# A change to a kernel

A Trainium2 kernel in raw Bass. Each change is traced through the code before it is run; then its result is given, and at the end why.

## The inputs

The reference program's inputs, by name, type and shape:

~~~text
dense_ctx: float32 [512, 16]
ids: int32 [512, 39]
tbl_0: float32 [125000, 16]
tbl_1: float32 [1000, 16]
tbl_2: float32 [1250, 16]
tbl_3: float32 [12500, 16]
tbl_4: float32 [1250, 16]
tbl_5: float32 [1000, 16]
tbl_6: float32 [125000, 16]
tbl_7: float32 [1250, 16]
tbl_8: float32 [1000, 16]
tbl_9: float32 [1000, 16]
tbl_10: float32 [1000, 16]
tbl_11: float32 [12500, 16]
tbl_12: float32 [125000, 16]
tbl_13: float32 [12500, 16]
tbl_14: float32 [1250, 16]
tbl_15: float32 [125000, 16]
tbl_16: float32 [12500, 16]
tbl_17: float32 [1250, 16]
tbl_18: float32 [1250, 16]
tbl_19: float32 [125000, 16]
tbl_20: float32 [1250, 16]
tbl_21: float32 [1250, 16]
tbl_22: float32 [12500, 16]
tbl_23: float32 [1000, 16]
tbl_24: float32 [12500, 16]
tbl_25: float32 [125000, 16]
tbl_26: float32 [1250, 16]
tbl_27: float32 [125000, 16]
tbl_28: float32 [12500, 16]
tbl_29: float32 [125000, 16]
tbl_30: float32 [125000, 16]
tbl_31: float32 [1250, 16]
tbl_32: float32 [1000, 16]
tbl_33: float32 [125000, 16]
tbl_34: float32 [1000, 16]
tbl_35: float32 [125000, 16]
tbl_36: float32 [12500, 16]
tbl_37: float32 [1250, 16]
tbl_38: float32 [12500, 16]
W_top1: float32 [272, 512]
b_top1: float32 [512]
W_top2: float32 [512, 256]
b_top2: float32 [256]
W_top3: float32 [256, 1]
L0_rec_W0: float32 [1521, 128]
L0_rec_W1: float32 [4992, 128]
~~~

## The kernel

This version passes the check below. Parts that the changes do not touch are left out, as marked.

~~~python
from contextlib import ExitStack
import concourse.bass as bass
import concourse.mybir as mybir
import numpy as np
F = 39
D = 16
B = 512
O = 128
P = 128
TILES = B // P
PARTS = 3
R = PARTS * F
PAIRS = F * (F + 1) // 2
PT = 7
REST_T = PT - 1
REST_LO = slice(64, 64 + F)
SELECTS = 3
BASES = ((0, 5, 10, 13, 20), (0, 14, 3, 16, 21), (0, 8, 12, 14, 17))
CHAIN = (1, 3, 0, 2, 4)
LEAD = 2
CH = 512
CB = CH // D
CPT = P // CB
CHUNKS = TILES * CPT
SUBS = CH // P
SB = P // D
GW = F + 1
STEPS = CHUNKS * PT
SPT = CPT * PT
LAG = 5
B_RING = 2
DIRECT = [[1, 3, 5], [], [], []]
WHOLE = 3
Z_LAG = 2
Z_RING = 6
F_RING = 3
RING = LAG + 2
assert RING == PT
LOOK_P = 125
LOOK_CUT = 112
LOOK_MAX = 1250
LOOKS = [19, 19, 8, 8]
LOOK_SPLIT = 9
HALF_B = 5
IDS_GROUP = 4
CUTS = [[19, 34], [26, 33], [22, 31], [22, 31]]
FREE_FIRST = 8
WARM = (6, 4, 4, 2, 2)
PACED_FROM = 40
PACE = (1, 1)
W1_PIECES = 3
COPY_XI = PT - 1 + LAG
TURN_XI = COPY_XI + 2
G_AT = [TURN_XI + 2, TURN_XI + 5]
GPC = len(G_AT)
GS = SUBS // GPC
HB = SB // 2
FILL_A = 4
FILL_B = 3
EMBED_AT = [10, SPT + 2]
SPLIT_AT = [[], [8, 14, 19], [9, 16, 22], [9, 16, 22]]
LINE_AT = [[1, 2, 3], [10, 16, 21], [11, 18, 24], [11, 18, 24]]
X_AT = [[], [21, 22], [23, 24], [23, 24]]
A_AT = [0, 24, 25, 25]
B_AT = [0, 25, 26, 26]
S2_AT = SPT - PT + G_AT[-1] + 1
S2_STEPS = [SPT - 2] * (TILES - 2) + [16]
TOP_AT = [64, 92, 113, 120, 121]
MLP_AT = STEPS + LAG
ZS_AT = [112, 114]
HID1, HID2, DC = 512, 256, 16
H1T, H2T = HID1 // P, HID2 // P
CTX_CHUNK = 6
CTX_AT = 9 * PT
CTX_ROWS = 96
XJ = 2
LAST = MLP_AT + 2 * (H1T + H2T)
def direct(s):
    return s % PT in DIRECT[s // (CPT * PT)]
SPLITS = [sum(not direct(q) for q in range(s)) for s in range(STEPS)]
DIRECT_STEPS = [s for s in range(STEPS) if direct(s)]
def chunk_at(s, offset):
    i, rest = divmod(s - offset, PT)
    return i if rest == 0 and 0 <= i < CHUNKS else None
def build(nc, ids, row_numbers, small_tables, tables, order, dense_t, w0_pair, w0_mirror, w1,
          wt1, bt1, wt2, bt2, wt3, select, ident16, ident32, lines, out):
    f32, bf16, f32r, i32, u8 = mybir.dt.float32, mybir.dt.bfloat16, mybir.dt.float32r, mybir.dt.int32, mybir.dt.uint8
    ACT, ALU = mybir.ActivationFunctionType, mybir.AluOpType
    rows_of = [tables[f].shape[0] for f in order]
    small = sum(n <= LOOK_MAX for n in rows_of)
    blocks_of = [n // LOOK_P for n in rows_of[:small]]
    classes = []
    for n in range(small):
        if classes and blocks_of[n] == blocks_of[classes[-1][0]]:
            classes[-1] = (classes[-1][0], n + 1)
        else:
            classes.append((n, n + 1))
    class_blocks = [blocks_of[lo] for lo, hi in classes]
    assert LOOKS[0] == LOOKS[1] == small and max(LOOKS[2:]) <= min(LOOK_SPLIT, classes[0][1])
    look_banks = [(0, LOOK_SPLIT), (LOOK_SPLIT, small)]
# ... lines 101 to 104 left out
    groups = [list(zip([0] + cuts, cuts + [F])) for cuts in CUTS]
# ... lines 106 to 115 left out
    split_no = {}
    for bt in range(TILES):
# ... lines 118 to 120 left out
    with ctx:
        def sb(name, shape, dt=f32):
            return ctx.enter_context(nc.sbuf_tensor(name, shape, dt))
        def bank(name):
            return ctx.enter_context(nc.psum_tensor(name, [P, 512], f32))
        def sem(name):
            return ctx.enter_context(nc.semaphore(name))
        ids_sb = sb("ids_sb", [P, TILES, F], i32)
        feat = sb("feat", [P, 2, F * D])
        feat_mem = feat[:, :, :].rearrange("p s c -> p (s c)")
        feat_top = feat_mem.bitcast(bf16).rearrange("p (s m d h) -> p s m d h", s=2, d=D, h=2)
        feat_bytes = feat_mem.bitcast(u8).rearrange("p (s c w) -> p s c w", s=2, w=4)
        rest = sb("rest", [P, F * D])
        rest_top = rest[:, :].bitcast(bf16).rearrange("p (m d h) -> p m d h", d=D, h=2)
        parts = sb("parts", [P, D, PARTS, F], bf16)
        ctx_whole = sb("ctx_whole", [CTX_ROWS, 2, B])
        xs = sb("xs", [R, 2, P, D], bf16)
        factors = sb("factors", [P, F_RING, 2, CH])
        sel = sb("sel", [R, SELECTS + 2, P], bf16)
        id16 = sb("id16", [P, P], bf16)
        id32 = sb("id32", [P, P])
        z = sb("z", [P, Z_RING, CH])
        z_hi = sb("z_hi", [P, RING, CH], f32r)
        z_lo = sb("z_lo", [P, RING, CH], f32r)
        w0p = sb("w0p", [P, PT, O])
        w0_hi = sb("w0_hi", [P, PT, O], f32r)
        w0_lo = sb("w0_lo", [P, PT, O], f32r)
        w0_rest = sb("w0_rest", [P, O], f32r)
        xi = sb("xi", [O, CH])
# ... lines 150 to 169 left out
        GATE = [0, 3 * P, B]
# ... lines 171 to 184 left out
        taken = {}
        def lodge(home, size):
            at = taken.get(home, 0)
            taken[home] = at + size
            assert at + size <= homes[home].shape[1]
            return homes[home][:, at:at + size]
        table, table_top, table_bytes = [], [], []
        for (lo, hi), c in zip(classes, class_blocks):
            mem = lodge("g", PARTS * (hi - lo) * c * D)[0:LOOK_P]
            table.append(mem.rearrange("p (k c) -> p k c", k=PARTS))
            table_bytes.append(mem[:, 0:(hi - lo) * c * D].bitcast(u8).rearrange("p (n m w) -> p w n m", w=4, n=hi - lo))
            table_top.append(mem.bitcast(bf16).rearrange("p (k n c d h) -> p k n c d h", k=PARTS, n=hi - lo, d=D, h=2))
        mem = lodge("g", 2 * TILES * F)
        ids_f = mem.rearrange("p (h c) -> p h c", h=2)
        ids_top = mem.bitcast(bf16).rearrange("p (h t f w) -> p h t f w", h=2, t=TILES, w=2)
        look_words = [len(ts) * (hi - lo) * P // 2 for ts, lo, hi in looks]
        ids16 = [lodge(home, words)[0:LOOK_P].bitcast(mybir.dt.int16).rearrange("p (t n b) -> p t n b", t=len(look[0]), b=P)
                 for home, words, look in zip(("g", "factors", "wt1"), look_words, looks)]
        one_hot_mem = [[lodge(home, look_words[k]) for home in names]
                       for k, names in enumerate((("z", "z", "wt2", "z"), ("w1", "w1", "w1", "factors")))]
        for words in look_words[2:]:
            one_hot_mem.append([homes[home][:, at:at + words] for home in ("z", "wt2")
                                for at in range(0, homes[home].shape[1] - words + 1, words)][:look_blocks[2]])
        match_ring = [len(mem) for mem in one_hot_mem]
        one_hot = [[mem[0:LOOK_P].bitcast(bf16).rearrange("p (t n b) -> p t n b", t=len(ts), b=P)
                    for mem in one_hot_mem[k]] for k, (ts, lo, hi) in enumerate(looks)]
        b_bank = [bank(f"b_bank{j}") for j in range(B_RING)]
        l1_bank = [bank(f"l1_bank{j}") for j in range(2)]
        turn_bank = bank("turn_bank")
        g_bank = ctx.enter_context(nc.psum_tensor("g_bank", [P, 2, 512], f32))
        g_banks = [g_bank[:, h, :] for h in range(2)]
        s2_bank = bank("s2_bank")
        turn_banks = [turn_bank[:], g_banks[1], l1_bank[1][:], b_bank[1][:]]
        ids_banks = [turn_bank[:], g_banks[1], g_banks[0], s2_bank[:]]
        looked_banks = [[b[:] for b in b_bank], [b[:] for b in l1_bank], [g_banks[0]], [s2_bank[:]]]
        ids_in = sem("ids_in")
        turner_in = sem("turner_in")
        numbers_in = sem("numbers_in")
        table_in = [sem(f"table_in{k}") for k in range(len(classes))]
        table_split = sem("table_split")
        ids_cast = sem("ids_cast")
        ids_rest = sem("ids_rest")
        ids_turned = sem("ids_turned")
        ids_taken = sem("ids_taken")
        matched = sem("matched")
        looked_up = sem("looked_up")
        embedded = sem("embedded")
        consts_in = sem("consts_in")
        w0_in = sem("w0_in")
        w1_in = sem("w1_in")
        mlp_in = sem("mlp_in")
# ... lines 236 to 242 left out
        rest2 = sem("rest2")
# ... lines 244 to 293 left out
        fill = {job: (k, n) for k, jobs in enumerate(fills) for n, job in enumerate(jobs)}
        def after(sems, *job):
            k, n = fill[job]
            return sems[k], n + 1
        def turn_bank_of(*job):
            return turn_banks[fill[job][0]]
        line_pieces = [sum(len(groups[b]) for b in range(t)) for t in range(TILES + 1)]
        MLP_MM = H1T + H2T + 1
        mlp_bank = [*b_bank, l1_bank[0], s2_bank, *b_bank]
        @block.gpsimd
        def _(pool):
            pool.wait_ge(ids_in, 16)
            sent = 0
            for bt in range(TILES):
                if bt >= 2:
                    pool.wait_ge(*after(turn_filled, "x", bt - 2, XJ - 1))
                    pool.wait_ge(lined, line_pieces[bt - 1])
                for k, (lo, hi) in enumerate(groups[bt]):
                    for n in range(max(lo, LOOKS[bt]), hi):
                        if bt == 0 and sent >= FREE_FIRST:
                            pool.wait_ge(looked_up, sent - FREE_FIRST + 1)
                        if bt and sent >= PACED_FROM:
                            pool.wait_ge(l1_used, (sent - PACED_FROM) * PACE[0] // PACE[1] + 1)
                        nc.gpsimd.indirect_dma_start(
                            feat[:, bt % 2, n * D:(n + 1) * D], None, tables[order[n]],
                            bass.IndirectOffsetOnAxis(ids_sb[:, bt, order[n]:order[n] + 1], 0)
                        ).then_inc(gathered[bt, k], 16)
                        sent += 1
        @block.sync
        def _(sp):
            def bring_table(k):
                for lo, hi in ((0, LOOK_CUT), (LOOK_CUT, LOOK_P)):
                    sp.dma_start(table[k][lo:hi, 0, :], small_tables[k][lo:hi, :]).then_inc(table_in[k], 16)
            sp.dma_start(ids_sb[:], ids).then_inc(ids_in, 16)
            sp.dma_start(id16[:], ident16).then_inc(turner_in, 16)
            sp.dma_start(numbers[:], row_numbers).then_inc(numbers_in, 16)
            bring_table(0)
            for k in range(1, len(classes)):
                bring_table(k)
            sp.dma_start(id32[:], ident32).then_inc(consts_in, 16)
            sp.dma_start(sel[:], select).then_inc(consts_in, 16)
            sp.dma_start(w0p[:], w0_pair.rearrange("t p o -> p t o")).then_inc(w0_in, 16)
            sp.dma_start(w0m, w0_mirror.rearrange("t p o -> p t o")).then_inc(w0_in, 16)
            def spread_lines(bt):
                sp.wait_ge(lined, line_pieces[bt + 1])
                sp.dma_start(lines[bt], line[:, bt % 2, :, :]).then_inc(line_out[bt], 16)
                sp.wait_ge(line_out[bt], 16)
                if bt >= 2:
                    sp.wait_ge(g_summed, CPT * GPC * (bt - 1))
                for b in range(SB):
                    sp.dma_start(diag[b * D:(b + 1) * D, bt % 2, :, b % HB, :],
                                 lines[bt, b::SB].rearrange("r d m -> d r m")).then_inc(diag_in[bt % 2], 16)
            sp.wait_ge(zeroed, 4)
            sp.wait_ge(ones_set, 1)
            for i in range(CHUNKS):
                if i:
                    sp.wait_ge(l1_used, PT * (i - 1) + 1)
                if i % CPT == 0:
                    spread_lines(i // CPT)
                if i == CTX_CHUNK:
                    sp.wait_ge(ctx_zeroed, 1)
                    for lo in range(0, CTX_ROWS, 32):
                        sp.dma_start(ctx_whole[lo:lo + DC, 0, :], dense_t).then_inc(ctx_in, 16)
                        sp.dma_start(ctx_whole[lo:lo + DC, 1, :], wt1[2 * P:2 * P + DC, :]).then_inc(ctx_in, 16)
                if i < W1_PIECES:
                    if i == 0:
                        sp.wait_ge(looked_up, first_match[-1])
                    m = slice(i * F // W1_PIECES, (i + 1) * F // W1_PIECES)
                    sp.dma_start(w1_sb[:, m, :], w1.rearrange("(m n) o -> n m o", n=O)[:, m, :]).then_inc(w1_in, 16)
                if i == W1_PIECES:
                    sp.dma_start(wt1_sb[:], wt1[0:2 * P, :].rearrange("(k p) h -> p k h", p=P)).then_inc(mlp_in, 16)
                    sp.dma_start(wt2_sb[:], wt2.rearrange("(k p) h -> p k h", p=P)).then_inc(mlp_in, 16)
                    sp.dma_start(wt3_sb[:], wt3).then_inc(mlp_in, 16)
                    sp.dma_start(bt1_sb[:], bt1).then_inc(mlp_in, 16)
                    sp.dma_start(bt2_sb[:], bt2).then_inc(mlp_in, 16)
            sp.wait_ge(y_copied, 2)
            sp.dma_start(out.rearrange("b o -> o b"), y_sb[:]).then_inc(y_out, 16)
            sp.wait_ge(y_out, 16)
        @block.scalar
        def _(act):
            def take_x(bt, k, first=0, signal=None):
                end = CB if signal else P
                act.wait_ge(*after(turn_filled, "x", bt, k))
                nc.scalar.activation(
                    xs[:, bt % 2, first:end, k * D // XJ:(k + 1) * D // XJ],
                    turn_bank_of("x", bt, k)[0:R, :].bitcast(bf16).rearrange("p (d b) -> p b d", b=P)[:, first:end, :],
                    ACT.Copy).then_inc(signal or turn_taken[fill["x", bt, k][0]], 1)
            def take_factor(name, i):
                act.wait_ge(*after(turn_filled, name, i, 0))
                if i >= F_RING:
                    act.wait_ge(product, PT * (i - F_RING + 1))
                k = fill[name, i, 0][0]
                nc.scalar.activation(factors[:, i % F_RING, "ab".index(name), :], turn_banks[k],
                                     ACT.Copy).then_inc(turn_taken[k], 1)
            def keep_line(bt, k):
                lo, hi = groups[bt][k]
                if bt >= 2:
                    act.wait_ge(line_out[bt - 2], 16)
                act.wait_ge(rest1, split_no[bt, k] + 1)
                nc.scalar.activation(line[:, bt % 2, :, lo:hi],
                                     feat[:, bt % 2, lo * D:hi * D].rearrange("p (m d) -> p d m", d=D),
                                     ACT.Copy).then_inc(lined, 1)
            def take_ids(job):
                t, j = ids_jobs[job]
                lo, hi = ids_groups[t][j]
                act.wait_ge(ids_turned, job + 1)
                k = next(k for k, look in enumerate(looks) if t in look[0] and look[1] <= lo < look[2])
                nc.scalar.activation(ids16[k][:, looks[k][0].index(t), lo - looks[k][1]:hi - looks[k][1], :],
                                     ids_banks[job % len(ids_banks)][0:LOOK_P, 0:(hi - lo) * P].rearrange(
                                         "p (n b) -> p n b", b=P),
                                     ACT.Copy).then_inc(ids_taken, 1)
            def split_table(k, first, end):
                act.wait_ge(table_in[k], 32)
                nc.scalar.activation(table_top[k][:, 1:PARTS, :, first:end, :, 1].rearrange("p k n c d -> p k n (c d)"),
                                     table_bytes[k][:, 0:2, :, first * D:end * D], ACT.Copy).then_inc(table_split, 1)
            def embed(t):
                if t < 2:
                    act.wait_ge(looked_up, first_match[2])
                    banks = look_banks
                else:
                    act.wait_ge(looked_up, first_match[-1])
                    banks = [(0, LOOKS[t])]
                    act.wait_ge(*after(turn_filled, "x", t - 2, XJ - 1))
                    act.wait_ge(lined, line_pieces[t - 1])
                for bank, (lo, hi) in enumerate(banks):
                    found = looked_banks[t][bank][:, 0:(hi - lo) * PARTS * D].rearrange("p (n k d) -> p n k d", k=PARTS, d=D)
                    nc.scalar.activation(feat_top[:, t % 2, lo:hi, :, 1], found[:, :, 0, :], ACT.Copy)
                    nc.scalar.activation(
                        feat_bytes[:, t % 2, lo * D:hi * D, 0:2].rearrange("p (n d) w -> p n w d", d=D),
                        found[:, :, 1:PARTS, :], ACT.Copy).then_inc(embedded, 1)
            def keep_top(bt, k):
                lo, hi = groups[bt][k]
                if lo < LOOKS[bt]:
                    act.wait_ge(embedded, embeds[bt])
                if hi > LOOKS[bt]:
                    act.wait_ge(gathered[bt, k], 16 * (hi - max(lo, LOOKS[bt])))
                if bt:
                    act.wait_ge(*after(turn_filled, "x", bt - 1, XJ - 1))
                nc.scalar.activation(parts[:, :, 0, lo:hi], feat_top[:, bt % 2, lo:hi, :, 1].rearrange("p m d -> p d m"),
                                     ACT.Copy).then_inc(kept, 1)
            def keep_next(bt, k):
                lo, hi = groups[bt][k]
                act.wait_ge(rest1, split_no[bt, k] + 1)
                nc.scalar.activation(parts[:, :, 1, lo:hi], rest_top[:, lo:hi, :, 1].rearrange("p m d -> p d m"),
                                     ACT.Copy).then_inc(kept, 1)
            act.wait_ge(ids_in, 16)
            nc.scalar.activation(ids_f[:, 0, :], ids_sb[:, :, :].rearrange("p t f -> p (t f)"),
                                 ACT.Copy).then_inc(ids_cast, 1)
            for job in range(ids_done[0]):
                take_ids(job)
            split_table(0, 0, class_blocks[0])
            for job in range(ids_done[0], ids_done[1]):
                take_ids(job)
            split_table(1, 0, HALF_B)
            split_table(1, HALF_B, class_blocks[1])
            for job in range(ids_done[1], len(ids_jobs)):
                take_ids(job)
            def zero_diag(i):
                for h in range(2):
                    r = slice(h * CPT * SUBS // 2, (h + 1) * CPT * SUBS // 2)
                    nc.scalar.activation(diag[:, i, r, :, :].rearrange("p r b m -> p r (b m)"),
                                         z1[:, 0:HB * GW].unsqueeze(1).broadcast_to([P, CPT * SUBS // 2, HB * GW]),
                                         ACT.Copy).then_inc(zeroed, 1)
            act.wait_ge(zero_src, 1)
            zero_diag(0)
            zero_diag(1)
            act.wait_ge(w0_summed, 1)
            nc.scalar.activation(w0_hi[:], w0p[:], ACT.Copy).then_inc(w0_rounded, 1)
            embed(0)
            keep_top(0, 0)
# ... lines 464 to 472 left out
            def round_z(s):
                if direct(s):
                    return
                at = SPLITS[s] % Z_RING
                act.wait_ge(product, s + 1)
                if s >= RING:
                    act.wait_ge(l1_used, s - RING + 1)
                nc.scalar.activation(z_hi[:, s % RING, :], z[:, at, :], ACT.Copy).then_inc(rounded, 1)
            def take_g(j):
                bt, n = divmod(j, CPT * GPC)
                act.wait_ge(g_summed, j + 1)
                if bt >= 2 and n == 0:
                    act.wait_ge(s2_done, bt - 1)
                    act.wait_ge(z_copied, 2 * (bt - 1))
                to = g[:, bt % 2, :, n * GS * SB:(n + 1) * GS * SB]
                nc.scalar.activation(to.rearrange("p m (k q) -> p m k q", k=2),
                                     g_bank[:, :, 0:GS * HB * GW].rearrange("p k (q m) -> p m k q", m=GW),
                                     ACT.Copy).then_inc(g_copied, 1)
            def take_xi(i):
                act.wait_ge(l1_used, PT * (i + 1))
                if i:
                    act.wait_ge(xi_turned, i)
                nc.scalar.activation(xi[:], l1_bank[i % 2][:], ACT.Copy).then_inc(xi_copied, 1)
            def take_xit(i):
                act.wait_ge(xi_turned, i + 1)
                if i >= 2:
                    act.wait_ge(g_summed, GPC * (i - 1))
                nc.scalar.activation(xit[:, i % 2, :], l1_bank[i % 2][:], ACT.Copy).then_inc(xit_copied, 1)
            def relu(m, k):
                lo, hi = GATE[m:m + 2]
                if m == 0 and k == 0:
                    act.wait_ge(mlp_in, 16 * 5)
                    act.wait_ge(s2_done, TILES - 1)
                act.wait_ge(mlp_mm, MLP_MM * m + k + 1)
                h, bias, j = (h1, bt1_sb, k) if k < H1T else (h2, bt2_sb, k - H1T)
                nc.scalar.activation(h[:, j, lo:hi], mlp_bank[k][:, 0:hi - lo], ACT.Relu,
                                     bias=bias[:, j:j + 1]).then_inc(mlp_act, 1)
            for s in range(LAST):
# ... lines 511 to 560 left out
                if s >= MLP_AT and (s - MLP_AT) % 2 == 0 and (s - MLP_AT) // 2 < H1T + H2T:
# ... lines 562 to 565 left out
                    if k < H1T:
                        act.wait_ge(mlp_act, k + 1)
                        nc.scalar.activation(h1_hi[k], h1[:, k, 0:early], ACT.Copy).then_inc(h1_rounded, 1)
            for k in range(H1T + H2T):
                relu(1, k)
        @block.vector
        def _(dve):
            def rest_hi(bt, k):
                lo, hi = groups[bt][k]
                cols = slice(lo * D, hi * D)
                if lo < LOOKS[bt]:
                    dve.wait_ge(embedded, embeds[bt])
                if hi > LOOKS[bt]:
                    dve.wait_ge(gathered[bt, k], 16 * (hi - max(lo, LOOKS[bt])))
                if bt:
                    dve.wait_ge(rest2, split_no[bt - 1, len(groups[bt - 1]) - 1] + 1)
                    dve.wait_ge(kept, 2 * split_no[bt, 0])
                top = feat_top[:, bt % 2, lo:hi, :, 1].rearrange("p m d -> p (m d)")
                nc.vector.tensor_sub(rest[:, cols], feat[:, bt % 2, cols], top).then_inc(rest1, 1)
            def rest_mid(bt, k):
                lo, hi = groups[bt][k]
                dve.wait_ge(rest1, split_no[bt, k] + 1)
                if bt:
                    dve.wait_ge(*after(turn_filled, "x", bt - 1, XJ - 1))
                nc.vector.tensor_sub(parts[:, :, 2, lo:hi],
                                     rest[:, lo * D:hi * D].rearrange("p (m d) -> p d m", d=D),
                                     rest_top[:, lo:hi, :, 1].rearrange("p m d -> p d m")).then_inc(rest2, 1)
            nc.vector.memset(z1[:, 0:SB * GW], 0.0).then_inc(zero_src, 1)
            nc.vector.memset(line[:, :, :, F:GW], 1.0).then_inc(ones_set, 1)
            def match(k, first, end):
                t, lo, hi = looks[k]
                first_number = sum(class_blocks[:look_class[k]])
                for c in range(first, end):
                    if c == 0:
                        dve.wait_ge(ids_taken, ids_done[k])
                    if k == 2 and c == 0:
                        dve.wait_ge(looked_up, first_match[1])
                    if c >= match_ring[k]:
                        dve.wait_ge(looked_up, first_match[k] + c - match_ring[k] + 1)
                    nc.vector.tensor_scalar(one_hot[k][c % match_ring[k]].rearrange("p t n b -> p (t n b)"),
                                            ids16[k].rearrange("p t n b -> p (t n b)"),
                                            numbers[0:LOOK_P, first_number + c:first_number + c + 1], None,
                                            ALU.is_equal).then_inc(matched, 1)
            def split_w0():
                dve.wait_ge(w0_rounded, 1)
                nc.vector.tensor_sub(w0_lo[:], w0p[:], w0_hi[:].bitcast(f32)).then_inc(w0_summed, 1)
                high, low = (numbers[:, k:k + 1] for k in (sum(class_blocks), sum(class_blocks) + 1))
                nc.vector.tensor_scalar(w0_rest[:], w0_hi[:, REST_T, :].bitcast(f32), high, None,
                                        ALU.mult).then_inc(w0_split, 1)
                dve.wait_ge(w0_summed, 2)
                dve.wait_ge(w0_split, 1)
                nc.vector.scalar_tensor_tensor(w0_rest[:], w0_lo[:, REST_T, :].bitcast(f32), low, w0_rest[:].bitcast(f32),
                                               ALU.mult, ALU.add).then_inc(w0_split, 1)
            dve.wait_ge(ids_cast, 1)
            nc.vector.tensor_sub(ids_f[:, 1, :], ids_f[:, 0, :],
                                 ids_top[:, 0, :, :, 1].rearrange("p t f -> p (t f)")).then_inc(ids_rest, 1)
            dve.wait_ge(numbers_in, 16)
            for k in range(2):
                match(k, 0, look_blocks[k])
            dve.wait_ge(w0_in, 32)
            nc.vector.tensor_add(w0p[:], w0p[:], w0m).then_inc(w0_summed, 1)
            if late:
                match(2, 0, look_blocks[2])
            split_w0()
            for k in range(len(groups[0])):
                rest_hi(0, k)
                rest_mid(0, k)
            def take_x(first, end, signal):
                dve.wait_ge(*after(turn_filled, "x", 0, 1))
                nc.vector.tensor_copy(
                    xs[:, 0, first:end, D // XJ:D],
                    turn_bank_of("x", 0, 1)[0:R, :].bitcast(bf16).rearrange("p (d b) -> p b d", b=P)[:, first:end, :]
                ).then_inc(signal, 1)
            take_x(0, CB, chunk0_taken)
            dve.wait_ge(*after(turn_filled, "b", 0, 0))
            nc.vector.tensor_copy(factors[:, 0, 1, :], b_bank[1][:]).then_inc(turn_taken[3], 1)
            def multiply(s):
                i, u = divmod(s, PT)
# ... lines 644 to 659 left out
                else:
                    dve.wait_ge(selected, SELECTS * i + j + 1)
                    other = b_bank[(SELECTS * i + j) % B_RING][:]
                nc.vector.tensor_tensor(target, one, other, ALU.mult).then_inc(product, 1)
            def rest_z(s):
                if direct(s):
                    return
                dve.wait_ge(rounded, SPLITS[s] + 1)
                if s >= RING:
                    dve.wait_ge(l1_used, s - RING + 1)
                low, rows = (z_lo, slice(0, P)) if s % PT != REST_T else (z_hi, REST_LO)
                nc.vector.tensor_sub(low[rows, s % RING, :], z[rows, SPLITS[s] % Z_RING, :],
                                     z_hi[rows, s % RING, :].bitcast(f32)).then_inc(remainder, 1)
            def copy_pooled(bt):
                dve.wait_ge(g_copied, CPT * GPC * (bt + 1))
                if bt == 0:
                    dve.wait_ge(zeroed, 4)
                nc.vector.tensor_copy(z1[:, bt * P:(bt + 1) * P], g[:, bt % 2, F, :]).then_inc(z_copied, 1)
            def copy_z(bt):
                dve.wait_ge(s2_done, bt + 1)
                nc.vector.tensor_copy(z2[:, bt * P:(bt + 1) * P], s2_bank[:, 0:P]).then_inc(z_copied, 1)
            for s in range(LAST):
# ... lines 682 to 688 left out
                if s == CTX_CHUNK * PT:
                    nc.vector.memset(ctx_whole[:], 0.0).then_inc(ctx_zeroed, 1)
                if s == CTX_AT + 1:
                    dve.wait_ge(ctx_rounded, 2)
# ... lines 693 to 703 left out
                for j, at in enumerate(TOP_AT[1:3]):
                    if s == at:
                        dve.wait_ge(top_rounded, 1)
                        if j:
                            dve.wait_ge(l1_used, STEPS - PT + 3)
                        nc.vector.tensor_sub(wt1_lo[j], wt1_sb[:, j, :], wt1_hi[:, j, :].bitcast(f32)).then_inc(top_split, 1)
                if s == TOP_AT[4]:
                    dve.wait_ge(top_rounded, 2)
                    dve.wait_ge(l1_used, STEPS - PT + 5)
                    nc.vector.tensor_sub(wt2_lo, wt2_sb[:], wt2_hi.bitcast(f32)).then_inc(top_split, 1)
                for j, (at, part) in enumerate(zip(ZS_AT, (z1, z2))):
                    if s == at:
                        dve.wait_ge(zs_rounded, j + 1)
                        nc.vector.tensor_sub(zs_lo[j], part[:, 0:early], zs_hi[j].bitcast(f32)).then_inc(zs_split, 1)
                if s >= MLP_AT and (s - MLP_AT) % 2 == 0 and (s - MLP_AT) // 2 < H1T:
                    k = (s - MLP_AT) // 2
                    dve.wait_ge(h1_rounded, k + 1)
                    nc.vector.tensor_sub(h1_lo[k], h1[:, k, 0:early], h1_hi[k].bitcast(f32)).then_inc(h1_split, 1)
                tile, k = divmod(s - S2_AT, SPT)
                if 0 <= tile < TILES - 1 and k == 1:
# ... lines 724 to 728 left out
            for m in range(2):
                lo, hi = GATE[m:m + 2]
                dve.wait_ge(mlp_mm, MLP_MM * (m + 1))
                nc.vector.tensor_copy(y_sb[:, lo:hi], l1_bank[1][0:1, lo:hi]).then_inc(y_copied, 1)
        @block.tensor
        def _(pe):
            def turn_ids(job):
                t, j = ids_jobs[job]
                lo, hi = ids_groups[t][j]
                if job >= len(ids_banks):
                    pe.wait_ge(ids_taken, job - len(ids_banks) + 1)
                for n in range(lo, hi):
                    for h in range(2):
                        last = nc.tensor.matmul(ids_banks[job % len(ids_banks)][0:LOOK_P, (n - lo) * P:(n - lo + 1) * P],
                                                ids_top[:, h, t, order[n]:order[n] + 1, 1].broadcast_to([P, LOOK_P]),
                                                id16[:], start=h == 0, stop=h == 1)
                last.then_inc(ids_turned, 1)
            def look_up(k, first, end):
                ts, lo, hi = looks[k]
                for c in range(first, end):
                    pe.wait_ge(matched, first_match[k] + c + 1)
                    for j, t in enumerate(ts):
                        banks = look_banks if t < 2 else [(0, LOOKS[t])]
                        for n in range(lo, hi):
                            bank = next(x for x, b in enumerate(banks) if b[0] <= n < b[1])
                            at = (n - banks[bank][0]) * PARTS * D
                            last = nc.tensor.matmul(looked_banks[t][bank][:, at:at + PARTS * D],
                                                    one_hot[k][c % match_ring[k]][:, j, n - lo, :],
                                                    table_top[look_class[k]][:, :, n - lo, c, :, 1],
                                                    start=(t, bank) not in opened,
                                                    stop=c == look_blocks[k] - 1 and n == banks[bank][1] - 1)
                            opened.add((t, bank))
                    last.then_inc(looked_up, 1)
            def turn_free(*job):
                k, n = fill[job]
                if n:
                    pe.wait_ge(turn_taken[k], n)
            def turn_x(bt, k):
                turn_free("x", bt, k)
                if k == 0:
                    pe.wait_ge(rest2, split_no[bt, len(groups[bt]) - 1] + 1)
                    pe.wait_ge(kept, 2 * (split_no[bt, len(groups[bt]) - 1] + 1))
                bank16 = turn_bank_of("x", bt, k).bitcast(bf16)
                for j in range(D // XJ):
                    last = nc.tensor.transpose(bank16[0:R, j * P:(j + 1) * P],
                                               parts[:, k * D // XJ + j, :, :].rearrange("p k m -> p (k m)"),
                                               id16[:])
                last.then_inc(turn_filled[fill["x", bt, k][0]], 1)
            def features_there(i):
                bt, c = divmod(i, CPT)
                if i == 0:
                    pe.wait_ge(chunk0_taken, XJ)
                elif c == 0 or i == 1:
                    for k in range(XJ):
                        pe.wait_ge(*after(turn_taken, "x", bt, k))
            def columns(bt, c):
                return xs[:, bt % 2, c * CB:(c + 1) * CB, :].rearrange("p b d -> p (b d)")
            def fill_factor(name, i):
                turn_free(name, i, 0)
                features_there(i)
                k = fill[name, i, 0][0]
                nc.tensor.matmul(turn_banks[k], sel[:, SELECTS + "ab".index(name), :], columns(i // CPT, i % CPT),
                                 start=True, stop=True).then_inc(turn_filled[k], 1)
            def select(i, j):
                q = SELECTS * i + j
                if j == 0:
                    features_there(i)
                if q >= B_RING:
                    before, number = divmod(q - B_RING, SELECTS)
                    pe.wait_ge(product, PT * before + 2 * number + 2)
                elif q == 1:
                    pe.wait_ge(*after(turn_taken, "b", 0, 0))
                nc.tensor.matmul(b_bank[q % B_RING][:], sel[:, j, :], columns(*divmod(i, CPT)),
                                 start=True, stop=True).then_inc(selected, 1)
            def layer1(s):
                i, u = divmod(s, PT)
                bank, t = l1_bank[i % 2], s % RING
                if s == 0:
                    pe.wait_ge(w0_split, 2)
                if direct(s):
                    pe.wait_ge(product, s + 1)
                else:
                    pe.wait_ge(remainder, SPLITS[s] + 1)
                if u == 0 and i >= 2:
                    pe.wait_ge(xit_copied, i - 1)
                if direct(s):
                    nc.tensor.matmul(bank[:], w0p[:, t, :], direct_z[:, (s - SPLITS[s]) % WHOLE, :],
                                     start=u == 0, stop=False).then_inc(l1_used, 1)
                elif u == REST_T:
                    nc.tensor.matmul(bank[:], w0_rest[:], z_hi[:, t, :], start=False, stop=True).then_inc(l1_used, 1)
                else:
                    nc.tensor.matmul(bank[:], w0_hi[:, t, :], z_hi[:, t, :], start=u == 0, stop=False)
                    nc.tensor.matmul(bank[:], w0_hi[:, t, :], z_lo[:, t, :], start=False, stop=False)
                    nc.tensor.matmul(bank[:], w0_lo[:, t, :], z_hi[:, t, :],
                                     start=False, stop=False).then_inc(l1_used, 1)
            def turn_xi(i):
                pe.wait_ge(xi_copied, i + 1)
                for r in range(SUBS):
                    last = nc.tensor.transpose(l1_bank[i % 2][:, r * P:(r + 1) * P], xi[:, r * P:(r + 1) * P], id32[:])
                last.then_inc(xi_turned, 1)
# ... lines 829 to 849 left out
            def layer2(bt, first, end):
# ... lines 851 to 862 left out
                if end == F:
                    last.then_inc(s2_done, 1)
            def split_mlp1(k):
                o = mlp_bank[k][:, 0:early]
                h = slice(k * P, (k + 1) * P)
                nc.tensor.matmul(o, wt1c_sb[:, h], dt_sb[:, 0:early], start=True, stop=False)
                for j in range(2):
                    nc.tensor.matmul(o, wt1_hi[:, j, h], zs_hi[j], start=False, stop=False)
                    nc.tensor.matmul(o, wt1_hi[:, j, h], zs_lo[j], start=False, stop=False)
                    last = nc.tensor.matmul(o, wt1_lo[j][:, h], zs_hi[j], start=False, stop=j == 1)
                last.then_inc(mlp_mm, 1)
            def split_mlp2(k):
                o = mlp_bank[H1T + k][:, 0:early]
                h = slice(k * P, (k + 1) * P)
                for kk in range(H1T):
                    if k == 0:
                        if kk == 0:
                            pe.wait_ge(top_split, 3)
                        pe.wait_ge(h1_split, kk + 1)
                    nc.tensor.matmul(o, wt2_hi[:, kk, h], h1_hi[kk], start=kk == 0, stop=False)
                    nc.tensor.matmul(o, wt2_hi[:, kk, h], h1_lo[kk], start=False, stop=False)
                    last = nc.tensor.matmul(o, wt2_lo[:, kk, h], h1_hi[kk], start=False, stop=kk == H1T - 1)
                last.then_inc(mlp_mm, 1)
            def mlp1(m, k, first=True, second=True):
                lo, hi = GATE[m:m + 2]
                o = mlp_bank[k][:, 0:hi - lo]
                h = slice(k * P, (k + 1) * P)
                if first:
                    if m:
                        pe.wait_ge(mlp_act, (H1T + H2T))
                    nc.tensor.matmul(o, wt1c_sb[:, h], dt_sb[:, lo:hi], start=True, stop=False)
                    nc.tensor.matmul(o, wt1_sb[:, 0, h], z1[:, lo:hi], start=False, stop=False)
                if second:
                    nc.tensor.matmul(o, wt1_sb[:, 1, h], z2[:, lo:hi], start=False, stop=True).then_inc(mlp_mm, 1)
            def mlp2(m, k):
                lo, hi = GATE[m:m + 2]
                for kk in range(H1T):
                    if k == 0:
                        pe.wait_ge(mlp_act, (H1T + H2T) * m + kk + 1)
                    last = nc.tensor.matmul(mlp_bank[H1T + k][:, 0:hi - lo], wt2_sb[:, kk, k * P:(k + 1) * P],
                                            h1[:, kk, lo:hi], start=kk == 0, stop=kk == H1T - 1)
                last.then_inc(mlp_mm, 1)
            def mlp3(m):
                lo, hi = GATE[m:m + 2]
                if m:
                    pe.wait_ge(y_copied, 1)
                for k in range(H2T):
                    pe.wait_ge(mlp_act, (H1T + H2T) * m + H1T + k + 1)
                    last = nc.tensor.matmul(l1_bank[1][0:1, lo:hi], wt3_sb[:, k:k + 1], h2[:, k, lo:hi],
                                            start=k == 0, stop=k == H2T - 1)
                last.then_inc(mlp_mm, 1)
            def keep_warm(n, bank):
                for _ in range(n):
                    nc.tensor.matmul(bank[:], sel[:, 0, :], sel[:, 0:4, :].rearrange("p q c -> p (q c)"),
                                     start=True, stop=True)
            opened = set()
            pe.wait_ge(turner_in, 16)
            pe.wait_ge(ids_rest, 1)
            for job in range(8):
                turn_ids(job)
            pe.wait_ge(table_split, 1)
            look_up(0, 0, 2)
            for job in range(8, ids_done[1]):
                turn_ids(job)
            look_up(0, 2, look_blocks[0])
            middle = (ids_done[1] + len(ids_jobs) + 1) // 2
            for job in range(ids_done[1], middle):
                turn_ids(job)
            pe.wait_ge(table_split, 2)
            look_up(1, 0, 3)
            for job in range(middle, len(ids_jobs)):
                turn_ids(job)
            look_up(1, 3, HALF_B)
            pe.wait_ge(table_split, 3)
            look_up(1, HALF_B, look_blocks[1])
            pe.wait_ge(ids_taken, len(ids_jobs))
            if late:
                look_up(2, 0, look_blocks[2])
            pe.wait_ge(consts_in, 32)
            pe.wait_ge(embedded, embeds[0])
            keep_warm(WARM[0], b_bank[0])
            for k in range(len(groups[0]) - 1):
                pe.wait_ge(rest2, split_no[0, k] + 1)
                keep_warm(WARM[1 + k], b_bank[0])
            for k in range(XJ):
                turn_x(0, k)
            keep_warm(WARM[3], b_bank[0])
            pe.wait_ge(embedded, embeds[1])
            fill_factor("a", 0)
            fill_factor("b", 0)
            select(0, 0)
            for s in range(LAST):
                bt, v = divmod(s, SPT)
                i, u = divmod(s + LEAD, PT)
                if i < CHUNKS and u in (0, 2, 4):
                    select(i, u // 2)
# ... lines 959 to 966 left out
                        g_block(GPC * i + r)
                tile, k = divmod(s - S2_AT, SPT)
                if 0 <= tile < TILES - 1 and k < S2_STEPS[tile]:
                    layer2(tile, F * k // S2_STEPS[tile], F * (k + 1) // S2_STEPS[tile])
                if (i := chunk_at(s, FILL_B)) is not None and (i + 1) % CPT:
                    fill_factor("b", i + 1)
                if (i := chunk_at(s, FILL_A)) is not None and (i + 1) % CPT:
                    fill_factor("a", i + 1)
                if s < LAG:
                    keep_warm(WARM[4], l1_bank[0])
                if LAG <= s < STEPS + LAG:
                    layer1(s - LAG)
                if bt + 1 < TILES and v == A_AT[bt + 1]:
                    fill_factor("a", CPT * (bt + 1))
                if bt + 1 < TILES and v == B_AT[bt + 1]:
                    fill_factor("b", CPT * (bt + 1))
                if s >= MLP_AT and (s - MLP_AT) % 2 == 0 and (s - MLP_AT) // 2 < H1T + H2T:
                    k = (s - MLP_AT) // 2
                    if k == 0:
# ... lines 986 to 1034 left out
def _batches():
    return np.arange(B).reshape(-1, GS, 2, HB).transpose(0, 2, 1, 3).reshape(-1)
def _selections(factors):
    s = np.zeros((R, SELECTS + 2, P), np.float32)
    for q in range(SELECTS + 2):
        for p in range(P):
            if factors[q, p] >= 0:
                s[factors[q, p]::F, q, p] = 1.0
    return s
def kernel(**inputs):
# ... lines 1045 to 1049 left out
    order = sorted(range(F), key=lambda f: rows[f])
# ... lines 1051 to 1058 left out
            w0_mirror[t, p] = w0[m * F + n]
    small = [n for n in sorted(rows) if n <= LOOK_MAX]
    assert all(n % LOOK_P == 0 for n in small)
    blocks = sorted({n // LOOK_P for n in small})
    row_numbers = np.zeros((P, sum(blocks) + 2), np.float32)
    row_numbers[0:LOOK_P, 0:sum(blocks)] = np.concatenate(
        [np.arange(LOOK_P * c).reshape(LOOK_P, c) for c in blocks], axis=1)
    row_numbers[:, sum(blocks)], row_numbers[:, sum(blocks) + 1] = ~second, second
    arrays = {
        "ids": np.ascontiguousarray(a["ids"].reshape(TILES, P, F).transpose(1, 0, 2)),
        "dense_t": np.ascontiguousarray(a["dense_ctx"][_batches()].T),
        "w0_pair": w0_pair,
        "w0_mirror": w0_mirror,
        "w1": a["L0_rec_W1"],
        "wt1": a["W_top1"],
        "bt1": np.ascontiguousarray(a["b_top1"].reshape(H1T, P).T),
        "wt2": a["W_top2"],
        "bt2": np.ascontiguousarray(a["b_top2"].reshape(H2T, P).T),
        "wt3": np.ascontiguousarray(a["W_top3"].reshape(H2T, P).T),
        "row_numbers": row_numbers,
        "select": _selections(factors).astype(ml_dtypes.bfloat16),
        "ident16": np.eye(P, dtype=ml_dtypes.bfloat16),
        "ident32": np.eye(P, dtype=np.float32),
    }
    for k, c in enumerate(blocks):
        arrays[f"small_{k}"] = np.concatenate([a[f"tbl_{f}"].reshape(LOOK_P, c * D) for f in order
                                               if rows[f] == LOOK_P * c], axis=1)
    arrays.update({f"tbl_{f}": a[f"tbl_{f}"] for f in range(F)})
    nc = bacc.Bacc("TRN2", target_bir_lowering=False, num_devices=1)
    aps = {k: nc.dram_tensor(k, v.shape, mybir.dt.from_np(v.dtype), kind="ExternalInput").ap()
           for k, v in arrays.items()}
    tables = [aps.pop(f"tbl_{f}") for f in range(F)]
    small_tables = [aps.pop(f"small_{k}") for k in range(len(blocks))]
    lines = nc.dram_tensor("lines", (TILES, P, D, GW), mybir.dt.float32, kind="Internal").ap()
    out = nc.dram_tensor("y", (B, 1), mybir.dt.float32, kind="ExternalOutput").ap()
# ... lines 1094 to 1097 left out
~~~

## The check

Each version is built for the chip and then run in the instruction-level simulator with its race detector on. The run must end, and the outputs must be finite and agree with the reference within bounds. A version can fail by a data race, a semaphore race, a deadlock, NaN or inf, wrong values, a read of memory that it has not written, or a refusal by the build. The simulator fills memory that was never written with NaN and refuses most reads of bytes that still belong to an earlier tile.

## Change 1, to the kernel above

~~~diff
--- before.py
+++ after.py
@@ -45,9 +45,10 @@
 IDS_GROUP = 4
 CUTS = [[19, 34], [26, 33], [22, 31], [22, 31]]
 FREE_FIRST = 8
-WARM = (6, 4, 4, 2, 2)
-PACED_FROM = 40
-PACE = (1, 1)
+WARM = (6, 3, 2)
+BETWEEN, BETWEEN_FROM = 2, 13
+PACED_FROM = 26
+PACE = (7, 8)
 W1_PIECES = 3
 COPY_XI = PT - 1 + LAG
 TURN_XI = COPY_XI + 2
@@ -83,11 +84,13 @@
     i, rest = divmod(s - offset, PT)
     return i if rest == 0 and 0 <= i < CHUNKS else None
 def build(nc, ids, row_numbers, small_tables, tables, order, dense_t, w0_pair, w0_mirror, w1,
-          wt1, bt1, wt2, bt2, wt3, select, ident16, ident32, lines, out):
-    f32, bf16, f32r, i32, u8 = mybir.dt.float32, mybir.dt.bfloat16, mybir.dt.float32r, mybir.dt.int32, mybir.dt.uint8
+          wt1, bt1, wt2, bt2, wt3, select, ident_half, ident16, ident32, lines, out):
+    f32, bf16, f16, f32r, i32, u8 = (mybir.dt.float32, mybir.dt.bfloat16, mybir.dt.float16, mybir.dt.float32r,
+                                     mybir.dt.int32, mybir.dt.uint8)
     ACT, ALU = mybir.ActivationFunctionType, mybir.AluOpType
     rows_of = [tables[f].shape[0] for f in order]
     small = sum(n <= LOOK_MAX for n in rows_of)
+    assert LOOK_MAX <= 2048
     blocks_of = [n // LOOK_P for n in rows_of[:small]]
     classes = []
     for n in range(small):
@@ -137,6 +140,7 @@
         xs = sb("xs", [R, 2, P, D], bf16)
         factors = sb("factors", [P, F_RING, 2, CH])
         sel = sb("sel", [R, SELECTS + 2, P], bf16)
+        id_half = sb("id_half", [P, P], f16)
         id16 = sb("id16", [P, P], bf16)
         id32 = sb("id32", [P, P])
         z = sb("z", [P, Z_RING, CH])
@@ -194,9 +198,7 @@
             table.append(mem.rearrange("p (k c) -> p k c", k=PARTS))
             table_bytes.append(mem[:, 0:(hi - lo) * c * D].bitcast(u8).rearrange("p (n m w) -> p w n m", w=4, n=hi - lo))
             table_top.append(mem.bitcast(bf16).rearrange("p (k n c d h) -> p k n c d h", k=PARTS, n=hi - lo, d=D, h=2))
-        mem = lodge("g", 2 * TILES * F)
-        ids_f = mem.rearrange("p (h c) -> p h c", h=2)
-        ids_top = mem.bitcast(bf16).rearrange("p (h t f w) -> p h t f w", h=2, t=TILES, w=2)
+        ids_half = lodge("g", TILES * (small + 1) // 2).bitcast(f16)[:, 0:TILES * small].rearrange("p (t f) -> p t f", t=TILES)
         look_words = [len(ts) * (hi - lo) * P // 2 for ts, lo, hi in looks]
         ids16 = [lodge(home, words)[0:LOOK_P].bitcast(mybir.dt.int16).rearrange("p (t n b) -> p t n b", t=len(look[0]), b=P)
                  for home, words, look in zip(("g", "factors", "wt1"), look_words, looks)]
@@ -223,7 +225,6 @@
         table_in = [sem(f"table_in{k}") for k in range(len(classes))]
         table_split = sem("table_split")
         ids_cast = sem("ids_cast")
-        ids_rest = sem("ids_rest")
         ids_turned = sem("ids_turned")
         ids_taken = sem("ids_taken")
         matched = sem("matched")
@@ -312,11 +313,13 @@
                     for n in range(max(lo, LOOKS[bt]), hi):
                         if bt == 0 and sent >= FREE_FIRST:
                             pool.wait_ge(looked_up, sent - FREE_FIRST + 1)
+                        if bt and sent < PACED_FROM:
+                            pool.wait_ge(looked_up, BETWEEN * (sent - BETWEEN_FROM))
                         if bt and sent >= PACED_FROM:
                             pool.wait_ge(l1_used, (sent - PACED_FROM) * PACE[0] // PACE[1] + 1)
                         nc.gpsimd.indirect_dma_start(
                             feat[:, bt % 2, n * D:(n + 1) * D], None, tables[order[n]],
-                            bass.IndirectOffsetOnAxis(ids_sb[:, bt, order[n]:order[n] + 1], 0)
+                            bass.IndirectOffsetOnAxis(ids_sb[:, bt, n:n + 1], 0)
                         ).then_inc(gathered[bt, k], 16)
                         sent += 1
         @block.sync
@@ -325,11 +328,12 @@
                 for lo, hi in ((0, LOOK_CUT), (LOOK_CUT, LOOK_P)):
                     sp.dma_start(table[k][lo:hi, 0, :], small_tables[k][lo:hi, :]).then_inc(table_in[k], 16)
             sp.dma_start(ids_sb[:], ids).then_inc(ids_in, 16)
-            sp.dma_start(id16[:], ident16).then_inc(turner_in, 16)
+            sp.dma_start(id_half[:], ident_half).then_inc(turner_in, 16)
             sp.dma_start(numbers[:], row_numbers).then_inc(numbers_in, 16)
             bring_table(0)
             for k in range(1, len(classes)):
                 bring_table(k)
+            sp.dma_start(id16[:], ident16).then_inc(consts_in, 16)
             sp.dma_start(id32[:], ident32).then_inc(consts_in, 16)
             sp.dma_start(sel[:], select).then_inc(consts_in, 16)
             sp.dma_start(w0p[:], w0_pair.rearrange("t p o -> p t o")).then_inc(w0_in, 16)
@@ -437,8 +441,7 @@
                 nc.scalar.activation(parts[:, :, 1, lo:hi], rest_top[:, lo:hi, :, 1].rearrange("p m d -> p d m"),
                                      ACT.Copy).then_inc(kept, 1)
             act.wait_ge(ids_in, 16)
-            nc.scalar.activation(ids_f[:, 0, :], ids_sb[:, :, :].rearrange("p t f -> p (t f)"),
-                                 ACT.Copy).then_inc(ids_cast, 1)
+            nc.scalar.activation(ids_half, ids_sb[:, :, 0:small], ACT.Copy).then_inc(ids_cast, 1)
             for job in range(ids_done[0]):
                 take_ids(job)
             split_table(0, 0, class_blocks[0])
@@ -616,9 +619,6 @@
                 dve.wait_ge(w0_split, 1)
                 nc.vector.scalar_tensor_tensor(w0_rest[:], w0_lo[:, REST_T, :].bitcast(f32), low, w0_rest[:].bitcast(f32),
                                                ALU.mult, ALU.add).then_inc(w0_split, 1)
-            dve.wait_ge(ids_cast, 1)
-            nc.vector.tensor_sub(ids_f[:, 1, :], ids_f[:, 0, :],
-                                 ids_top[:, 0, :, :, 1].rearrange("p t f -> p (t f)")).then_inc(ids_rest, 1)
             dve.wait_ge(numbers_in, 16)
             for k in range(2):
                 match(k, 0, look_blocks[k])
@@ -738,10 +738,9 @@
                 if job >= len(ids_banks):
                     pe.wait_ge(ids_taken, job - len(ids_banks) + 1)
                 for n in range(lo, hi):
-                    for h in range(2):
-                        last = nc.tensor.matmul(ids_banks[job % len(ids_banks)][0:LOOK_P, (n - lo) * P:(n - lo + 1) * P],
-                                                ids_top[:, h, t, order[n]:order[n] + 1, 1].broadcast_to([P, LOOK_P]),
-                                                id16[:], start=h == 0, stop=h == 1)
+                    last = nc.tensor.matmul(ids_banks[job % len(ids_banks)][0:LOOK_P, (n - lo) * P:(n - lo + 1) * P],
+                                            ids_half[:, t, n:n + 1].broadcast_to([P, LOOK_P]), id_half[:],
+                                            start=True, stop=True)
                 last.then_inc(ids_turned, 1)
             def look_up(k, first, end):
                 ts, lo, hi = looks[k]
@@ -917,7 +916,7 @@
                                      start=True, stop=True)
             opened = set()
             pe.wait_ge(turner_in, 16)
-            pe.wait_ge(ids_rest, 1)
+            pe.wait_ge(ids_cast, 1)
             for job in range(8):
                 turn_ids(job)
             pe.wait_ge(table_split, 1)
@@ -938,15 +937,13 @@
             pe.wait_ge(ids_taken, len(ids_jobs))
             if late:
                 look_up(2, 0, look_blocks[2])
-            pe.wait_ge(consts_in, 32)
+            pe.wait_ge(consts_in, 48)
             pe.wait_ge(embedded, embeds[0])
             keep_warm(WARM[0], b_bank[0])
-            for k in range(len(groups[0]) - 1):
-                pe.wait_ge(rest2, split_no[0, k] + 1)
-                keep_warm(WARM[1 + k], b_bank[0])
+            pe.wait_ge(rest2, split_no[0, len(groups[0]) - 2] + 1)
+            keep_warm(WARM[1], b_bank[0])
             for k in range(XJ):
                 turn_x(0, k)
-            keep_warm(WARM[3], b_bank[0])
             pe.wait_ge(embedded, embeds[1])
             fill_factor("a", 0)
             fill_factor("b", 0)
@@ -973,7 +970,7 @@
                 if (i := chunk_at(s, FILL_A)) is not None and (i + 1) % CPT:
                     fill_factor("a", i + 1)
                 if s < LAG:
-                    keep_warm(WARM[4], l1_bank[0])
+                    keep_warm(WARM[2], l1_bank[0])
                 if LAG <= s < STEPS + LAG:
                     layer1(s - LAG)
                 if bt + 1 < TILES and v == A_AT[bt + 1]:
@@ -1065,7 +1062,7 @@
         [np.arange(LOOK_P * c).reshape(LOOK_P, c) for c in blocks], axis=1)
     row_numbers[:, sum(blocks)], row_numbers[:, sum(blocks) + 1] = ~second, second
     arrays = {
-        "ids": np.ascontiguousarray(a["ids"].reshape(TILES, P, F).transpose(1, 0, 2)),
+        "ids": np.ascontiguousarray(a["ids"][:, order].reshape(TILES, P, F).transpose(1, 0, 2)),
         "dense_t": np.ascontiguousarray(a["dense_ctx"][_batches()].T),
         "w0_pair": w0_pair,
         "w0_mirror": w0_mirror,
@@ -1077,6 +1074,7 @@
         "wt3": np.ascontiguousarray(a["W_top3"].reshape(H2T, P).T),
         "row_numbers": row_numbers,
         "select": _selections(factors).astype(ml_dtypes.bfloat16),
+        "ident_half": np.eye(P, dtype=np.float16),
         "ident16": np.eye(P, dtype=ml_dtypes.bfloat16),
         "ident32": np.eye(P, dtype=np.float32),
     }
~~~

### Trace

1. The hunks, in order.
- Constants: `WARM` becomes (6, 3, 2), `BETWEEN, BETWEEN_FROM = 2, 13` are new, `PACED_FROM` goes 40 to 26, `PACE` goes to (7, 8).
- Signature: `ident_half`, `f16`, an assert on `LOOK_MAX`.
- SBUF: `id_half` [128, 128] f16; in home "g", `ids_half` replaces `ids_f`/`ids_top`.
- Semaphore `ids_rest` is removed.
- Pool: a new `looked_up` wait for `sent < PACED_FROM`; the index column becomes `n`.
- SP: `id_half` counts on `turner_in`, `id16` on `consts_in`.
- ACT: one cast to `ids_half`. DVE: the subtraction and its wait are removed.
- PE: one f16 matmul per feature in place of two; `ids_cast` awaited; `consts_in` 48; warm-up calls rearranged.
- Host: `ids` columns permuted by `order`; `ident_half` array.

2. Index permutation. Host: `a["ids"][:, order]` puts feature `order[n]` in column n, and `order` is set before `arrays`. Pool gathers `tables[order[n]]` with `ids_sb[:, bt, n:n+1]`: the pair matches. The lookup reads `ids_half[:, t, n:n+1]`, cast from `ids_sb[:, :, 0:small]`, so column n is again feature `order[n]`. No printed line still indexes ids by `order[n]`. Consistent.

3. Size of `ids_half`. `small` is `LOOKS[0]` = 19. The lodge takes 4 * 20 // 2 = 40 fp32 words, 80 f16; `[:, 0:76]` rearranges to [128, 4, 19]. The old lodge took 2 * 4 * 39 = 312 words, so home "g" uses 272 words less and its assert is easier. `ids16[0]` merely moves down within "g". Does the move expose it to the later `take_g` writes? `take_g` waits `g_summed`, incremented by PE after every `look_up`, which waits `matched` from the DVE reader. Reads of `ids_half` are PE matmuls earlier in the same stream. Ordered.

4. Precision. Ids of small tables are below 1250. Is f16 exact there? An 11-bit significand holds every integer to 2048, and the new assert demands `LOOK_MAX <= 2048`. The matmul forms sum over p of ids[p] * I[p, b] = ids[b] on all 125 output rows, with one nonzero product and an fp32 result. All 128 rows of both operands are written (the cast covers every partition; `id_half` is a full DMA), so no NaN enters through a zero product. The result equals the old high-plus-rest sum.

5. Legality of the f16 operands. `ids_half[...]` broadcasts one column to 125 with step 0, the shape the bf16 form had; its partitions come from dim 0. Both operands are f16 in SBUF; the output is fp32 PSUM, at most 4 * 128 = 512 columns, one bank. `start=True, stop=True` on each n clears the bank's written bits, but the Trainium skill's PSUM page says data stay and only bits clear; each column block is a single matmul, so nothing is lost. The ACT cast i32 to f16 writes SBUF, where the 4-byte PSUM write rule does not apply.

6. Who writes before the first read? PE waits `turner_in` 16, reached only by the full `id_half` DMA, then `ids_cast` 1, incremented by the ACT cast that itself waits `ids_in` 16. Both operands are covered. `id16` is first read by `turn_x`, after `pe.wait_ge(consts_in, 48)`: three DMAs of 16 each, id16, id32, sel. Waiting for the full sum is unaffected by completion order. No other printed line waits on `consts_in`.

7. Removed DVE block. With it go `dve.wait_ge(ids_cast, 1)` and the `ids_rest` increment. Did DVE need that order? Its next actions wait `numbers_in` 16, and `match` waits `ids_taken` before reading `ids16`. PE's sole `ids_rest` wait is replaced. No stranded waiter remains.

8. New Pool wait. Tile 0 sends n = 19..38, sent 0..19, with `looked_up` up to 12. Tile 1 has sent 20..39; for 20..25 it waits 14, 16, ..., 24. Does `looked_up` ever reach 24? It totals `first_match[-1]`, the blocks of all looks. The table row counts and the definition of `looks` are left out or given as inputs. The shape can be bounded: `HALF_B` 5 splits class 1, at most 10 blocks (1250 / 125); class 0 is smaller and is looked up twice. With blocks 8 and 10 the total is 26; the tables then fit "g" plausibly, and 2 * (26 - 13) = 26 meets that total exactly at `PACED_FROM`. With a much smaller class 0 (4 blocks, total 18) Pool would stop at sent 23, waiting for 20. The inputs' 1000 and 1250 rows over `LOOK_P` = 125 give 8 and 10 blocks; the definition of `looks` is left out, though the constants line up with 26.

9. Could that wait cycle, given enough blocks? All `look_up` calls precede PE's waits on embedding and features. They need ids, tables and one-hots; `match` waits only on `ids_taken`, earlier `looked_up` values and ring slots. None needs a tile 1 gather. No cycle.

10. New pace for tile 1. Sent 26 waits `l1_used` 1; sent 33 waits 7 * 7 // 8 + 1 = 7; sent 39 waits 13 * 7 // 8 + 1 = 12. Groups of tile 1 end at 26, 33, 39, so their last gathers are sent 26, 33, 39. `SPLIT_AT[1]` is [8, 14, 19]. Step index s reaches `l1_used` s + 1 at PE loop step s + 5, so 1, 7, 12 are emitted at loop steps 5, 11, 16, each before the consuming step. Their remainders lag by `Z_LAG` = 2 on DVE, so steps 0, 6, 11 are handled before 8, 14, 19. The loop lines calling these are left out, so this relies on the named offsets. PE's loop does not turn tile 1 until `X_AT[1]` = 21. No cycle.

11. Later tiles. Tile 2 has sent 40..70; groups end at 53, 62, 70 with waits 24, 32, 39; consumption is at 28 + 9, 16, 22 = 37, 44, 50. PE emits these at 28, 36, 43. Tile 3 groups end at 84, 93, 101, waits 51, 59, 66, consumed at 65, 72, 78; PE emits at 55, 63, 70. Maximum 66 is below 112. Slot reuse of `feat` still waits `turn_filled` and `lined`, untouched. Closed.

12. Warm-up. `len(groups[0]) - 2` = 1, so PE waits `rest2` for the second group; `turn_x` waits for the last itself. `keep_warm` still writes `b_bank[0]` only after `embedded` reaches `embeds[0]`. The dropped calls carried a weaker `rest2` wait only. `WARM[2]` = 2 equals the old `WARM[4]`, and index 2 is the last of the tuple.

13. Space and call. `id_half` adds 256 bytes per partition; several allocations are left out, so the total cannot be formed. The call of `build` is left out; the array key `ident_half` equals the parameter name.

14. Weighing. No race, wrong value or unwritten read appears. The riskiest new access is the f16 matmul on `ids_half` and `id_half`, closed by `pe.wait_ge(ids_cast, 1)` and `turner_in`. The residual risks are the block total against the wait for 24, and 256 bytes of space. The forecast is a pass.

Verdict before the run: it passes the check (chance of passing: 86 in 100).

### Result

The version passed the check. It also gave the right result on a Trainium2 chip.

## Why change 1 passed

A near version failed with a semaphore race:

~~~text
SemaphoreRace: The program ends on core 0 but no engine of the core is ordered after these semaphore increments. Wait for each on core 0 before the program ends (a plain Pool drain also waits for Pool's own DMAs):
  semaphore $112 consts_in: SP (I-468) (incremented it to 48)
~~~

From that version to this one:

~~~diff
--- before.py
+++ after.py
@@ -938,5 +938,5 @@
             if late:
                 look_up(2, 0, look_blocks[2])
-            pe.wait_ge(consts_in, 32)
+            pe.wait_ge(consts_in, 48)
             pe.wait_ge(embedded, embeds[0])
             keep_warm(WARM[0], b_bank[0])
~~~

The change moves `id16` off `turner_in` and onto `consts_in`: SP now issues `id16`, `id32` and `sel` there, each `.then_inc(consts_in, 16)`, so the semaphore ends at 48. The line that keeps this right is `pe.wait_ge(consts_in, 48)`.

The near version had three increments and `pe.wait_ge(consts_in, 32)`. Its message names the increment that took `consts_in` to 48: the program ends with no engine ordered after it. That is the rule deciding the case, and it comes from the message: some engine must be ordered after each DMA's increment before the program ends.

By the count alone there is a data side too. The Trainium skill's DMA page says two DMAs in flight on one semaphore can fill a count between them, so 32 of 48 need not mean any chosen two have landed. `keep_warm` reads `sel` soon after, and `turn_x` reads `id16`.

The other new operands hold: the full 16 on `turner_in` covers `id_half`, and `ids_cast` covers `ids_half`, whose integers up to 1250 float16 represents exactly.

The trace in hindsight. Step 6 decided it: three DMAs of 16 make 48, and the wait asks for 48. In step 3 the DVE reader is `match`, which reads `ids16[0]`; `ids_half` is read by PE's `turn_ids`, as that step's next sentence says. Steps 8, 10 and 13 rested on left-out lines: the block total, the calls that place splits, and the SBUF total. The pass settles those doubts for the simulator: the wait for 24 is met, the pacing does not hang, and `id_half` fits. The guess of 8 and 10 blocks fits the inputs: 1000 / 125 and 1250 / 125.

To carry over. When a DMA is moved onto another semaphore, recount that semaphore's increments and check that a wait asks for the new total before the first read of any of the buffers it covers. A wait for less is sound where each increment it does not count is ordered after that wait or after the increments it counts, and then it covers the buffers of the increments it counts; some engine must still be ordered after the other DMAs' increments before the program ends.
